# A change to a kernel

A Trainium2 kernel in raw Bass for eight cores. Each change is traced through the code before it is run; then its result is given, and at the end why.

## The inputs

From the reference program:

~~~python
kernel_name = 'mk_seq_postln_d1_jaxref_1024_3e93e3'
~~~

The reference program's inputs, by name, type and shape, before any split over the cores:

~~~text
L0_attn_x: float32 [8, 4096, 1024]
L0_attn_u: float32 [1024]
L0_attn_w: float32 [1024]
L0_attn_tmk: float32 [1024]
L0_attn_tmv: float32 [1024]
L0_attn_tmr: float32 [1024]
L0_attn_Wk: float32 [1024, 1024]
L0_attn_Wv: float32 [1024, 1024]
L0_attn_Wr: float32 [1024, 1024]
L0_attn_Wo: float32 [1024, 1024]
L0_attn_bo: float32 [1024]
L0_ffn_Wr: float32 [8, 1024]
L0_ffn_br: float32 [8]
L0_ffn_W1: float32 [8, 4096, 1024]
L0_ffn_b1: float32 [8, 4096]
L0_ffn_W2: float32 [8, 1024, 4096]
L0_ffn_b2: float32 [8, 1024]
L0_ffn_gamma: float32 [1024]
L0_ffn_beta: float32 [1024]
~~~

## The kernel

This version passes the check below. Parts that the changes do not touch are left out, as marked.

~~~python
import numpy as np
import concourse.bass as bass
import concourse.mybir as mybir
from concourse.bass_utils import run_bass_kernel_spmd
from contextlib import ExitStack
F32 = mybir.dt.float32
BF16 = mybir.dt.bfloat16
U32 = mybir.dt.uint32
AF = mybir.ActivationFunctionType
ALU = mybir.AluOpType
AX = mybir.AxisListType
T = 4096
D = 1024
JD = 8
E = 8
F = 4096
JF = 32
LN_EPS = 1e-5
TC = 512
NCH = T // TC
G8 = NCH * JD
B = 256
NB = (2 * T + E * (B - 1)) // B
REG = T
ID_ROWS = (REG * (E - 1) + (NB - E + 1) * B) // 2
NPAIR = JF // 2
SKIP = 1.0e6
WROWS = NPAIR * 128
NU = T // 256
IDW = 16
C_IO8, C_BASE, C_THR, C_IOB = 0, 8, 16, 32
C_OFFW = C_IOB + NB
C_TOK = C_OFFW + NPAIR
C_PID = C_TOK + T // 128
C_MSK = C_PID + 1
C_BR = C_MSK + 3
NCST = C_BR + E
def const_table():
    p = np.arange(128, dtype=np.float32)[:, None]
    one = np.ones((128, 1), np.float32)
    e = np.arange(E, dtype=np.float32)[None]
    thr = 256.0 * np.arange(16, dtype=np.float32)[None]
    thr[0, 0] = -1.0
    cols = [one * e, one * e * REG, one * thr, one * np.arange(NB, dtype=np.float32)[None],
            p + 128.0 * np.arange(NPAIR, dtype=np.float32)[None],
            p + 128.0 * np.arange(T // 128, dtype=np.float32)[None], p,
            (p == np.arange(3, dtype=np.float32)[None]).astype(np.float32)]
    return np.concatenate(cols, 1).astype(np.float32)
MIX_AT = (0, 2, 1, 2, 1, 2, 0, 0)
Z_AT = {2: 0, 4: 1, 6: 2}
def mix_units(j):
    lo = sum(MIX_AT[:j])
    return range(lo, lo + MIX_AT[j])
def dve_names():
    o = ["carry", "eps", "l32", "onesb", "onesf", "cum0", "x0", "idz", "umw", "n2w", "wmu", "wqbo",
         "bh", "bt", "bm", "bl", "bc1", "bc2", "bo3", "S", "rb"]
    def mix(n, j):
        return [f"xd{n}_{j}", f"mk{n}_{j}", f"mv{n}_{j}", f"mr{n}_{j}"]
    def z(n, tt):
        return [f"rt{n}_{tt}", f"z{n}_{tt}_0", f"z{n}_{tt}_1"]
    for j in range(JD):
        o += mix(0, j)
    o += ["xe0"]
    for s in range(NCH + 2):
        n, m = s - 1, s - 2
        for j in range(JD):
# ... lines 67 to 71 left out
            if j == 1:
                if s + 1 < NCH:
                    o += [f"xe{s + 1}"]
                if m >= 0:
                    o += [f"s4_{m}"]
# ... lines 77 to 115 left out
def act_names():
    o = ["sg0", "ra0", "rb0", "ea0", "eb0"]
    for s in range(NCH + 2):
        n, m = s - 1, s - 2
        for j in range(JD):
            g = s * JD + j
            if 1 <= g <= G8:
                o += [f"ln{g - 1}", f"rc{g - 1}"]
            if g + 1 < G8:
                o += [f"{k}{g + 1}" for k in ("ra", "rb", "ea", "eb")]
            if j == 0 and m >= 0:
                o += [f"sq{m}_3"]
            if j == 1 and m >= 0:
                o += [f"lv{m}", f"rs{m}"]
            if j == 4 and m >= 0:
                o += [f"ex{m}"]
            if 3 <= j <= 6 and m >= 0:
                o += [f"xb{m}_{j - 3}", f"x1_{m}_{j - 3}"]
            if j in (3, 5, 7) and 0 <= n < NCH:
                o += [f"sq{n}_{(j - 3) // 2}"]
            if j == 6 and s + 1 < NCH:
                o += [f"sg{s + 1}"]
    for b in range(NB):
        o += [f"h{b}_{jf}" for jf in range(JF)]
    for i in range(NU + 1):
        u, w = i, i - 1
        if u < NU:
            o += [f"A1_{u}_{k}" for k in range(2)]
        if w >= 0:
            o += [f"A4_{w}_{k}" for k in range(2)]
        if u < NU:
            o += [f"A2_{u}_{k}" for k in range(2)]
        if w >= 0:
            o += [f"A5_{w}_{k}" for k in range(2)]
        if u < NU:
            o += [f"A3_{u}_{k}" for k in range(2)]
        if w >= 0:
            o += [f"A6_{w}_{k}" for k in range(2)]
    return o
O_AFTER = {1: 0, 3: 1, 5: 2, 7: 3}
def pe_names():
    o = ["S", "boq", "xq0"]
    for s in range(NCH + 2):
        n, m = s - 1, s - 2
        for j in range(JD):
            g = s * JD + j
            if s < NCH:
                o += [f"k{g}", f"v{g}", f"r{g}"]
            if j == 0 and s + 1 < NCH:
                o += [f"xq{s + 1}"]
            if j == 5 and m >= 0:
                o += [f"rk{m}"]
            if j in O_AFTER and 0 <= n < NCH:
                o += [f"o{n}_{O_AFTER[j]}"]
        if s == 0:
            o += ["G"]
    o += ["tot", "tp0_0", "tp0_1"]
    for b in range(NB):
        o += [f"a{b}_{c}" for c in range(NPAIR)]
        if b + 1 < NB:
            o += [f"tp{b + 1}_0"]
        o += [f"d{b}_{c}" for c in range(NPAIR // 2)]
        if b + 1 < NB:
            o += [f"tp{b + 1}_1"]
        o += [f"d{b}_{c}" for c in range(NPAIR // 2, NPAIR)]
    return o
def values(order):
    t = {n: i + 1 for i, n in enumerate(order)}
    assert len(t) == len(order)
    return t
DVE = values(dve_names())
ACT = values(act_names())
PE = values(pe_names())
class Count:
    def __init__(self, table, sem):
        self.table, self.sem, self.n = table, sem, 0
    def __call__(self, ins, name):
        self.n += 1
        assert self.table[name] == self.n, (name, self.table[name], self.n)
        ins.then_inc(self.sem, 1)
def build():
    nc = bass.Bass("TRN2", target_bir_lowering=False)
    xH = nc.dram_tensor("xH", [128, JD, T], F32, kind="ExternalInput")
    xR = nc.dram_tensor("xR", [T, D], F32, kind="ExternalInput")
    wkH = nc.dram_tensor("wkH", [128, JD, D], F32, kind="ExternalInput")
    wvH = nc.dram_tensor("wvH", [128, JD, D], F32, kind="ExternalInput")
    wrH = nc.dram_tensor("wrH", [128, JD, D], F32, kind="ExternalInput")
    woH = nc.dram_tensor("woH", [128, JD, D], F32, kind="ExternalInput")
    wonH = nc.dram_tensor("wonH", [128, JD, D], F32, kind="ExternalInput")
    w1R = nc.dram_tensor("w1R", [E * WROWS, JD * 256], F32, kind="ExternalInput")
    w2R = nc.dram_tensor("w2R", [E * WROWS, 2 * D], F32, kind="ExternalInput")
    b1R = nc.dram_tensor("b1R", [E * 128, JF], F32, kind="ExternalInput")
    b2R = nc.dram_tensor("b2R", [E, D], F32, kind="ExternalInput")
    vecsH = nc.dram_tensor("vecsH", [128, 6, JD], F32, kind="ExternalInput")
    gbH = nc.dram_tensor("gbH", [128, 2, D], F32, kind="ExternalInput")
    boH = nc.dram_tensor("boH", [3, D], F32, kind="ExternalInput")
    wqH = nc.dram_tensor("wqH", [128, JD, E], F32, kind="ExternalInput")
    cstH = nc.dram_tensor("cstH", [128, NCST], F32, kind="ExternalInput")
    trH = nc.dram_tensor("trH", [128, 2, 128], F32, kind="ExternalInput")
    outH = nc.dram_tensor("outH", [T, D], F32, kind="ExternalOutput")
    idD = nc.dram_tensor("idD", [ID_ROWS, 2 * IDW], U32)
    x1bD = nc.dram_tensor("x1bD", [T, D], BF16)
    x1D = nc.dram_tensor("x1D", [T, D], F32)
    yD = nc.dram_tensor("yD", [NB * B, D], F32)
    with ExitStack() as stk:
        en = stk.enter_context
        regA = en(nc.sbuf_tensor("regA", [128, 16384], F32))
        regB = en(nc.sbuf_tensor("regB", [128, 18488], F32))
        regC = en(nc.sbuf_tensor("regC", [128, 14848], F32))
        cst = en(nc.sbuf_tensor("cst", [128, NCST], F32))
        vecs = en(nc.sbuf_tensor("vecs", [128, 6, JD], F32))
        dvec = en(nc.sbuf_tensor("dvec", [128, 3, JD], F32))
        wq = en(nc.sbuf_tensor("wq", [128, JD, E], F32))
        wqbo = en(nc.sbuf_tensor("wqbo", [128, JD, E], F32))
        gmat = en(nc.sbuf_tensor("gmat", [128, 2, JD, E], BF16))
        onesb = en(nc.sbuf_tensor("onesb", [128, 128], BF16))
        trid = en(nc.sbuf_tensor("trid", [128, 2, 128], BF16))
        bo3 = en(nc.sbuf_tensor("bo3", [3, D], BF16))
        carry = en(nc.sbuf_tensor("carry", [128, JD, 2], F32))
        epsc = en(nc.sbuf_tensor("epsc", [128, 1], F32))
        l32 = en(nc.sbuf_tensor("l32", [128, 1], F32))
        xqt = en(nc.sbuf_tensor("xqt", [128, 4, 4, E], F32))
        rts = en(nc.sbuf_tensor("rts", [128, 4, E], F32))
        srow = en(nc.sbuf_tensor("srow", [128, 2, E], F32))
        sums = en(nc.sbuf_tensor("sums", [128, 2, 4, 2], F32))
        sqs = en(nc.sbuf_tensor("sqs", [128, 2, 4], F32))
        st = en(nc.sbuf_tensor("st", [128, 6, 4], F32))
        lgt = en(nc.sbuf_tensor("lgt", [128, 4, 4, E], F32))
        mxv = en(nc.sbuf_tensor("mxv", [128, 4, 8], F32))
        mxi = en(nc.sbuf_tensor("mxi", [128, 4, 8], U32))
        ixf = en(nc.sbuf_tensor("ixf", [128, 4, 2], F32))
        ind = en(nc.sbuf_tensor("ind", [128, 2, 32, E], F32))
        indb = en(nc.sbuf_tensor("indb", [128, 4, E], BF16))
        cumb = en(nc.sbuf_tensor("cumb", [128, 5, E], BF16))
        wgt = en(nc.sbuf_tensor("wgt", [128, 2, 32], F32))
        rowf = en(nc.sbuf_tensor("rowf", [128, 2, 32], F32))
        rowu = en(nc.sbuf_tensor("rowu", [128, 2, 2, 4], U32))
        tab = en(nc.sbuf_tensor("tab", [128, 8, E], F32))
        idrow = en(nc.sbuf_tensor("idrow", [128, 2, 4, IDW], U32))
        idt = en(nc.sbuf_tensor("idt", [128, 3, 2 * IDW], U32))
        xidx = en(nc.sbuf_tensor("xidx", [128, NB], U32))
        widx = en(nc.sbuf_tensor("widx", [128, NB, NPAIR], U32))
        bidx = en(nc.sbuf_tensor("bidx", [128, 2, NB], U32))
        yidx = en(nc.sbuf_tensor("yidx", [128, 2, 32], U32))
        b1s = en(nc.sbuf_tensor("b1s", [128, JF], F32))
        cst2 = en(nc.sbuf_tensor("cst2", [128, 2, 2, 8], F32))
        psK = en(nc.psum_tensor("psK", [128, 512], F32))
        psV = [en(nc.psum_tensor(f"psV{i}", [128, 512], F32)) for i in range(2)]
        psR = [en(nc.psum_tensor(f"psR{i}", [128, 512], F32)) for i in range(2)]
        psO = [en(nc.psum_tensor(f"psO{i}", [128, 512], F32)) for i in range(2)]
        psM = en(nc.psum_tensor("psM", [128, 512], F32))
        sm_const = en(nc.semaphore("sm_const"))
        sm_w = [en(nc.semaphore(f"sm_proj{i}_loaded")) for i in range(4)]
        sm_wn = en(nc.semaphore("sm_won_loaded"))
        sm_tr = en(nc.semaphore("sm_trid_loaded"))
        sm_x = en(nc.semaphore("sm_x_loaded"))
        sm_xt = [en(nc.semaphore(f"sm_xtok_loaded{i}")) for i in range(2)]
        sm_x1 = en(nc.semaphore("sm_x1_stored"))
        sm_xb = en(nc.semaphore("sm_x1b_stored"))
        sm_idz = en(nc.semaphore("sm_ids_zeroed"))
        sm_id = [en(nc.semaphore(f"sm_ids_gathered{i}")) for i in range(3)]
        sm_sc = [en(nc.semaphore(f"sm_ids_scattered{i}")) for i in range(2)]
        sm_xg = [en(nc.semaphore(f"sm_rows_gathered{i}")) for i in range(2)]
        sm_b1 = en(nc.semaphore("sm_b1_loaded"))
        sm_b2 = en(nc.semaphore("sm_b2_loaded"))
        sm_w1 = [en(nc.semaphore(f"sm_w1_loaded{c}")) for c in range(NPAIR)]
        sm_w2 = [en(nc.semaphore(f"sm_w2_loaded{c}")) for c in range(NPAIR)]
        sm_y = [en(nc.semaphore(f"sm_y_stored{i}")) for i in range(2)]
        sm_gb = en(nc.semaphore("sm_gamma_loaded"))
        sm_cx = [en(nc.semaphore(f"sm_comb_x1_loaded{i}")) for i in range(3)]
        sm_cy = [en(nc.semaphore(f"sm_comb_y_gathered{i}")) for i in range(3)]
        sm_out = [en(nc.semaphore(f"sm_out_stored{i}")) for i in range(3)]
        sm_dve = en(nc.semaphore("sm_dve_step"))
        sm_act = en(nc.semaphore("sm_act_step"))
        sm_pe = en(nc.semaphore("sm_pe_step"))
        sm_pool = en(nc.semaphore("sm_pool_step"))
        blk = en(nc.Block())
        def carve(reg, off, *shape, dt=F32):
            n = int(np.prod(shape))
            if dt == BF16:
                ap = reg.ap()[:, off:off + n // 2].bitcast(BF16)
            else:
                ap = reg.ap()[:, off:off + n]
            if len(shape) > 1:
                dims = " ".join(f"d{i}" for i in range(len(shape)))
                ap = ap.rearrange(f"p ({dims}) -> p {dims}", **{f"d{i}": k for i, k in enumerate(shape)})
            return ap
        wproj = [carve(regA, 4096 * i, JD, D, dt=BF16) for i in range(4)]
        xch = carve(regB, 0, JD, TC + 1)
        oM = JD * (TC + 1)
        kmix = [carve(regB, oM + 2048 * i, JD, TC, dt=BF16) for i in range(2)]
        vmix = [carve(regB, oM + 4096 + 2048 * i, JD, TC, dt=BF16) for i in range(2)]
        rsig = carve(regB, oM + 8192, JD, TC, dt=BF16)
# ... lines 309 to 313 left out
        xtok = [carve(regC, 4096 + 4096 * i, 4, D) for i in range(2)]
        x1bf = carve(regC, 12288, 4, D, dt=BF16)
# ... lines 316 to 345 left out
        V_U, V_W, V_TMK, V_TMV, V_TMR, V_BO = range(6)
        D_UMW, D_N2W, D_WMU = range(3)
        def vcol(i, j):
            return vecs[:, i, j:j + 1]
        def dcol(i, j):
            return dvec[:, i, j:j + 1]
        psMb = psM.ap().bitcast(BF16).rearrange("p (j c) -> p j c", j=JD)
        def rep(ap, *shape):
            return ap.broadcast_to(list(shape))
        def cc_(lo, n):
            return cst[:, lo:lo + n]
        FB1 = [psK, psV[0], psV[1]]
        FB2 = [psR[0], psR[1], psO[0], psO[1]]
        ALL_CONST = 16 * 4
        @blk.sync
        def _(sp):
            sp.dma_start(xch[:, :, 1:TC + 1], xH.ap()[:, :, 0:TC]).then_inc(sm_x, 16)
            sp.dma_start(vecs[:], vecsH.ap()).then_inc(sm_const, 16)
            sp.dma_start(wq[:], wqH.ap()).then_inc(sm_const, 16)
            sp.dma_start(cst[:], cstH.ap()).then_inc(sm_const, 16)
            sp.dma_start(bof[0:3, :], boH.ap()).then_inc(sm_const, 16)
            for s in range(NCH + 2):
                m = s - 2
                if s + 1 < NCH:
                    sp.wait_ge(sm_act, ACT[f"sg{s}"])
                    t0 = (s + 1) * TC
                    sp.dma_start(xch, xH.ap()[:, :, t0 - 1:t0 + TC]).then_inc(sm_x, 16)
                if s == 0:
                    sp.dma_start(won, wonH.ap()).then_inc(sm_wn, 16)
                    sp.wait_ge(sm_dve, DVE["idz"])
                    idflat = idD.ap().rearrange("(p r) k -> p (r k)", p=128)
                    per = 2 * IDW * ID_ROWS // 128
                    for i, lo in enumerate(range(0, per, 2048)):
                        hi = min(per, lo + 2048)
                        sp.dma_start(idflat[:, lo:hi], idz[:, 0:hi - lo].bitcast(U32)).then_inc(sm_idz, 16)
                if m >= 0:
                    for tt in range(4):
                        sp.wait_ge(sm_act, ACT[f"x1_{m}_{tt}"])
                        r0 = m * TC + tt * 128
                        sp.dma_start(x1bD.ap()[r0:r0 + 128, :], x1bf[:, tt, :]).then_inc(sm_xb, 16)
                        sp.dma_start(x1D.ap()[r0:r0 + 128, :], xtok[m % 2][:, tt, :]).then_inc(sm_x1, 16)
                    sp.wait_ge(sm_x1, 64 * (m + 1))
                if s < NCH:
                    if s < 2:
                        sp.wait_ge(sm_pe, PE["G"])
                    sp.dma_start(xtok[s % 2], xR.ap()[s * TC:(s + 1) * TC, :].rearrange("(t p) d -> p t d", p=128)
                                 ).then_inc(sm_xt[s % 2], 16)
            for b in range(NB):
                for h in range(2):
                    sp.wait_ge(sm_dve, DVE[f"yo{b}_{2 * h + 1}"])
                    sp.dma_start(yD.ap()[b * B + h:(b + 1) * B:2, :], ys[b % 2][h]).then_inc(sm_y[b % 2], 16)
            sp.wait_ge(sm_pe, PE[f"d{NB - 1}_{NPAIR - 1}"])
            sp.dma_start(gambet, gbH.ap()).then_inc(sm_gb, 16)
            def load_x1(u):
                sp.dma_start(cbx[u % 3][:, :, 0, :],
                             x1D.ap()[u * 256:(u + 1) * 256, :].rearrange("(h p) d -> p h d", p=128)
                             ).then_inc(sm_cx[u % 3], 16)
# ... lines 403 to 414 left out
        def _(pool):
            pool.wait_ge(sm_x, 16)
            for i, src in enumerate((wkH, wvH, wrH, woH)):
                pool.dma_start(wproj[i], src.ap()).then_inc(sm_w[i], 16)
                if i == 0:
                    pool.dma_start(trid[:], trH.ap()).then_inc(sm_tr, 16)
# ... lines 421 to 423 left out
            def scatter(n):
                pool.wait_ge(sm_dve, DVE[f"td_{n}"])
                for tt in range(4):
                    for k in range(2):
                        pool.indirect_dma_start(
                            ids, bass.IndirectOffsetOnAxis(rowu[:, n % 2, k, tt:tt + 1], 0),
                            idrow[:, n % 2, tt, :], None).then_inc(sm_sc[n % 2], 16)
            def gather_ids(b):
                if b >= 3:
                    pool.wait_ge(sm_xg[(b - 3) % 2], 32 * ((b - 3) // 2 + 1))
                pool.indirect_dma_start(idt[:, b % 3, :], None, idD.ap(),
                                        bass.IndirectOffsetOnAxis(xidx[:, b:b + 1], 0)).then_inc(sm_id[b % 3], 16)
            def gather_x(b):
                pool.wait_ge(sm_id[b % 3], 16 * (b // 3 + 1))
                if b >= 2:
                    pool.wait_ge(sm_pe, PE[f"tp{b - 2}_1"])
                for h in range(2):
                    pool.indirect_dma_start(
                        xg[b % 2][h], None, x1bD.ap(), bass.IndirectOffsetOnAxis(idt[:, b % 3, IDW * h:IDW * h + 1], 0)
                        ).then_inc(sm_xg[b % 2], 16)
            def gather_b1(b):
                if b:
                    pool.wait_ge(sm_act, ACT[f"h{b - 1}_{JF - 1}"])
                pool.indirect_dma_start(
                    b1s[:], None, b1R.ap(), bass.IndirectOffsetOnAxis(bidx[:, 0, b:b + 1], 0),
                    bounds_check=lim_b1, oob_is_err=False).then_inc(sm_b1, 16)
            def gather_b2(b):
                if b:
                    pool.wait_ge(sm_dve, DVE[f"yo{b - 1}_3"])
                pool.indirect_dma_start(
                    b2t, None, b2R.ap(), bass.IndirectOffsetOnAxis(bidx[:, 1, b:b + 1], 0),
                    bounds_check=lim_b2, oob_is_err=False).then_inc(sm_b2, 16)
            def gather_w1(b, c):
                pool.wait_ge(sm_pe, PE[f"a{b - 1}_{c}"])
                pool.indirect_dma_start(
                    w1f[c], None, w1R.ap(),
                    bass.IndirectOffsetOnAxis(widx[:, b, c:c + 1], 0),
                    bounds_check=lim_w, oob_is_err=False).then_inc(sm_w1[c], 16)
            def gather_w2(b, c):
                pool.wait_ge(sm_pe, PE[f"d{b - 1}_{c}"])
                pool.indirect_dma_start(
                    w2f[c], None, w2R.ap(),
                    bass.IndirectOffsetOnAxis(widx[:, b, c:c + 1], 0),
                    bounds_check=lim_w, oob_is_err=False).then_inc(sm_w2[c], 16)
            pool.wait_ge(sm_idz, 48)
            for n in range(NCH - 1):
                scatter(n)
            pool.wait_ge(sm_dve, DVE[f"w{G8 - 1}"])
# ... lines 472 to 474 left out
            scatter(NCH - 1)
            for i in range(2):
# ... lines 477 to 480 left out
            pool.wait_ge(sm_xb, 64 * NCH)
# ... lines 482 to 500 left out
            def gather_y(u):
                for h in range(2):
                    for k in range(2):
                        pool.indirect_dma_start(
                            cb[u % 3][h][1 + k], None, yD.ap(),
                            bass.IndirectOffsetOnAxis(yidx[:, k, 2 * u + h:2 * u + h + 1], 0)
                            ).then_inc(sm_cy[u % 3], 16)
# ... lines 508 to 521 left out
        def _(v):
            done = Count(DVE, sm_dve)
            def own(name):
                v.wait_ge(sm_dve, DVE[name])
# ... lines 526 to 551 left out
            done(v.scalar_tensor_tensor(bo3[:], bog[0:3], cst[0:3, C_MSK + 2:C_MSK + 3], bof[0:3],
                                        ALU.mult, ALU.add), "bo3")
            v.wait_ge(sm_pe, PE["boq"])
            done(v.tensor_copy(srow[:, 0], psM[:, 0:E]), "S")
            done(v.tensor_add(srow[:, 1], psM[:, E:2 * E], cc_(C_BR, E)), "rb")
            def x_logits(n):
                v.wait_ge(sm_pe, PE[f"xq{n}"])
                done(v.tensor_copy(xqt[:, n % 4], psM[:, 0:4 * E].rearrange("p (t e) -> p t e", t=4)), f"xe{n}")
            def mix(n, j):
                if j == 0:
                    v.wait_ge(sm_x, 16 * (n + 1))
                    if n >= 2:
                        v.wait_ge(sm_pe, PE[f"v{8 * (n - 2) + 7}"])
                d = xdb[j % 2]
                xsh = xch[:, j, 0:TC]
                done(v.tensor_sub(d, xch[:, j, 1:TC + 1], xsh), f"xd{n}_{j}")
                own(f"xd{n}_{j}")
                done(v.scalar_tensor_tensor(kmix[n % 2][:, j, :], d, vcol(V_TMK, j), xsh, ALU.mult, ALU.add),
                     f"mk{n}_{j}")
                done(v.scalar_tensor_tensor(vmix[n % 2][:, j, :], d, vcol(V_TMV, j), xsh, ALU.mult, ALU.add),
                     f"mv{n}_{j}")
                if j == 0:
                    v.wait_ge(sm_pe, PE[f"xq{n}"])
                done(v.scalar_tensor_tensor(xsh, d, vcol(V_TMR, j), xsh, ALU.mult, ALU.add), f"mr{n}_{j}")
            def z_tile(n, tt):
                if tt == 0:
                    v.wait_ge(sm_xt[n % 2], 16 * (n // 2 + 1))
                v.wait_ge(sm_pe, PE[f"o{n}_{tt}"])
                done(v.tensor_copy(rts[:, tt], psM[:, 64 + E * tt:64 + E * (tt + 1)]), f"rt{n}_{tt}")
                for h in range(2):
                    xt = xtok[n % 2][:, tt, h * 512:(h + 1) * 512]
                    done(v.scalar_tensor_tensor(xt, psO[h][:], 1.0, xt, ALU.mult, ALU.add,
                                                accum_out=sums[:, n % 2, tt, h:h + 1]), f"z{n}_{tt}_{h}")
            def lohi(ap, lo):
                return ap[:, lo:lo + 1]
            for j in range(JD):
                mix(0, j)
            x_logits(0)
            for s in range(NCH + 2):
                n, m = s - 1, s - 2
                for j in range(JD):
                    g = s * JD + j
                    if j == 0 and s == 1:
                        v.wait_ge(sm_pe, PE["G"])
                        gps = psM[:, 0:64].rearrange("p (j e) -> p j e", j=JD)
                        done(v.tensor_copy(gmat[:, 0], gps), "gh")
# ... lines 598 to 607 left out
                    if j == 1:
                        if s + 1 < NCH:
                            x_logits(s + 1)
                        if m >= 0:
                            v.wait_ge(sm_act, ACT[f"sq{m}_3"])
                            own(f"s3_{m}")
                            done(v.scalar_tensor_tensor(st[:, 3], sqs[:, m % 2], 1.0 / D, st[:, 2],
                                                        ALU.mult, ALU.subtract), f"s4_{m}")
# ... lines 616 to 618 left out
                    if j == 2 and m >= 0:
                        v.wait_ge(sm_act, ACT[f"rs{m}"])
                        rstd = st[:, 4]
                        done(v.scalar_tensor_tensor(st[:, 5], st[:, 1], -1.0, rstd, ALU.mult, ALU.mult), f"s5_{m}")
                        done(v.tensor_add(lgt[:, 0], rts[:], xqt[:, m % 4]), f"l0_{m}")
# ... lines 624 to 711 left out
            def t1(i):
                return tab[:, i, :]
            def row(ap):
                return ap.rearrange("p (b o) -> p b o", o=1)
# ... lines 716 to 767 left out
            def evict_xt(b, i):
                v.wait_ge(sm_pe, PE[f"tp{b}_{i}"])
                done(v.tensor_copy(xT[b % 2][:, :, i * 128:(i + 1) * 128], psMb), f"xt{b}_{i}")
# ... lines 771 to 798 left out
            def cs_(u, k):
                return cst2[:, u % 2, :, k]
            def stats(u, name, a0, a1):
                done(v.tensor_scalar_mul(cs_(u, 2), cs_(u, a0), 1.0 / D), f"{name}_{u}_0")
                own(f"{name}_{u}_0")
                done(v.tensor_mul(cs_(u, 3), cs_(u, 2), cs_(u, 2)), f"{name}_{u}_1")
                own(f"{name}_{u}_1")
                done(v.scalar_tensor_tensor(cs_(u, 3), cs_(u, a1), 1.0 / D, cs_(u, 3), ALU.mult, ALU.subtract),
                     f"{name}_{u}_2")
            for i in range(NU + 1):
# ... lines 809 to 839 left out
                if u < NU:
                    v.wait_ge(sm_act, ACT[f"A2_{u}_1"])
                    done(v.scalar_tensor_tensor(cs_(u, 7), cs_(u, 2), -1.0, cs_(u, 6), ALU.mult, ALU.mult), f"c3_{u}")
                if w >= 0:
                    v.wait_ge(sm_act, ACT[f"A5_{w}_1"])
                    done(v.scalar_tensor_tensor(cs_(w, 7), cs_(w, 2), -1.0, cs_(w, 6), ALU.mult, ALU.mult), f"c6_{w}")
        @blk.scalar
        def _(a):
            done = Count(ACT, sm_act)
            def own(name):
                a.wait_ge(sm_act, ACT[name])
            def sigmoid(n):
                a.wait_ge(sm_dve, DVE[f"mr{n}_7"])
                if n:
                    a.wait_ge(sm_pe, PE[f"r{8 * n - 1}"])
                done(a.activation(rsig, xch[:, :, 0:TC], AF.Sigmoid), f"sg{n}")
            def evict_k(g):
                a.wait_ge(sm_pe, PE[f"k{g}"])
                if g >= 2:
                    a.wait_ge(sm_dve, DVE[f"w{g - 2}"])
                t, j = jt[g % 2], g % 8
                done(a.activation(t[:, 0], psK[:], AF.Relu, bias=dcol(D_WMU, j), scale=-1.0), f"ra{g}")
                done(a.activation(t[:, 1], psK[:], AF.Relu, bias=dcol(D_UMW, j)), f"rb{g}")
                own(f"ra{g}")
                done(a.activation(t[:, 0], t[:, 0], AF.Exp, scale=-1.0), f"ea{g}")
                own(f"rb{g}")
                done(a.activation(t[:, 1], t[:, 1], AF.Exp, bias=dcol(D_N2W, j), scale=-1.0), f"eb{g}")
            def square(n, tt):
                a.wait_ge(sm_dve, DVE[f"z{n}_{tt}_1"])
                if n or tt:
                    own(f"sq{n - (tt == 0)}_{(tt - 1) % 4}")
                done(a.activation(junk, xtok[n % 2][:, tt, :], AF.Square, accum_out=sqs[:, n % 2, tt:tt + 1]),
                     f"sq{n}_{tt}")
            sigmoid(0)
            a.wait_ge(sm_dve, DVE["bo3"])
            evict_k(0)
            for s in range(NCH + 2):
                n, m = s - 1, s - 2
                for j in range(JD):
# ... lines 879 to 885 left out
                    if g + 1 < G8:
                        evict_k(g + 1)
                    if j == 0 and m >= 0:
                        square(m, 3)
                    if j == 1 and m >= 0:
                        a.wait_ge(sm_dve, DVE[f"s4_{m}"])
                        done(a.activation(st[:, 4], st[:, 3], AF.Ln, bias=epsc[:, 0:1]), f"lv{m}")
                        own(f"lv{m}")
# ... lines 894 to 897 left out
                    if 3 <= j <= 6 and m >= 0:
                        tt = j - 3
                        if tt == 0:
                            a.wait_ge(sm_dve, DVE[f"s5_{m}"])
                            if m:
                                a.wait_ge(sm_xb, 64 * m)
                            else:
                                a.wait_ge(sm_idz, 48)
                        z = xtok[m % 2][:, tt, :]
                        done(a.activation(x1bf[:, tt, :], z, AF.Identity, bias=st[:, 5, tt:tt + 1],
                                          scale=st[:, 4, tt:tt + 1]), f"xb{m}_{tt}")
# ... lines 909 to 914 left out
            for b in range(NB):
                a.wait_ge(sm_b1, 16 * (b + 1))
                for jf in range(JF):
                    c, half = jf // 2, jf % 2
                    a.wait_ge(sm_pe, PE[f"a{b}_{c}"])
                    if b == 0 and jf == 0:
                        a.wait_ge(sm_x1, 64 * NCH)
                    done(a.activation(hT[:, jf, :], FB1[c % 3][:, half * B:(half + 1) * B], AF.Relu,
                                      bias=b1s[:, jf:jf + 1]), f"h{b}_{jf}")
            def square2(u, h, col):
                done(a.activation(cb[u % 3][h][1], cb[u % 3][h][2], AF.Square,
                                  accum_out=cst2[:, u % 2, h, col:col + 1]), f"A{1 if col == 1 else 4}_{u}_{h}")
            def rstd(u, name):
                done(a.activation(cst2[:, u % 2, :, 6], cst2[:, u % 2, :, 3], AF.Ln, bias=epsc[:, 0:1]),
                     f"{name}_{u}_0")
                own(f"{name}_{u}_0")
                done(a.activation(cst2[:, u % 2, :, 6], cst2[:, u % 2, :, 6], AF.Exp, scale=-0.5), f"{name}_{u}_1")
            def norm(u, h, name):
                done(a.activation(cb[u % 3][h][1], cb[u % 3][h][2], AF.Identity,
                                  bias=cst2[:, u % 2, h, 7:8], scale=cst2[:, u % 2, h, 6:7]), f"{name}_{u}_{h}")
# ... lines 935 to 959 left out
        def _(t):
# ... lines 961 to 967 left out
            def x_logits(n):
                t.wait_ge(sm_x, 16 * (n + 1))
                for tt in range(4):
                    for j in range(JD):
                        mm = t.matmul(psM[:, E * tt:E * (tt + 1)], xch[:, j, 1 + tt * 128:1 + (tt + 1) * 128],
                                      wq[:, j, :], start=(j == 0), stop=(j == JD - 1))
                done(mm, f"xq{n}")
            def project(out, w, jE, src):
                for i in range(JD):
                    mm = t.matmul(out, w[:, i, jE * 128:(jE + 1) * 128], src[:, i, :], start=(i == 0),
                                  stop=(i == JD - 1))
                return mm
            def o_tile(n, tt):
                ts = slice(tt * 128, (tt + 1) * 128)
                rt = psM[:, 64 + E * tt:64 + E * (tt + 1)]
                for je in range(JD):
                    lhs = wkvr[n % 2][:, je, ts]
                    for h in range(2):
                        t.matmul(psO[h][:], lhs, wproj[3][:, je, h * 512:(h + 1) * 512], start=(je == 0), stop=False)
                    for k in range(2):
                        last = je == JD - 1 and k == 1
                        t.matmul(rt, lhs, gmat[:, k, je, :], start=(je == 0 and k == 0), stop=last)
                for h in range(2):
                    mm = t.matmul(psO[h][:], onesb[0:3, :], bo3[:, h * 512:(h + 1) * 512], start=False, stop=True)
                done(mm, f"o{n}_{tt}")
            t.wait_ge(sm_dve, DVE["rb"])
            x_logits(0)
            for s in range(NCH + 2):
                n, m = s - 1, s - 2
                for j in range(JD):
                    g = s * JD + j
                    if s < NCH:
# ... lines 1000 to 1003 left out
                        if g:
                            t.wait_ge(sm_act, ACT[f"rb{g - 1}"])
                        done(project(psK[:], wproj[0], j, kmix[s % 2]), f"k{g}")
                        if s == 0 and j == 0:
# ... lines 1008 to 1013 left out
                        if j == 0:
                            t.wait_ge(sm_act, ACT[f"sg{s}"])
                        if g >= 2:
                            t.wait_ge(sm_dve, DVE[f"q{g - 2}"])
                        done(project(psR[g % 2][:], wproj[2], j, rsig), f"r{g}")
                    if j == 0 and s + 1 < NCH:
                        if s == 0:
                            t.wait_ge(sm_dve, DVE["xe0"])
                        elif s == 1:
                            t.wait_ge(sm_dve, DVE["gl"])
                        else:
                            t.wait_ge(sm_dve, DVE[f"rt{m}_3"])
                        x_logits(s + 1)
                    if j == 5 and m >= 0:
                        if m == 0:
                            t.wait_ge(sm_tr, 16)
                        t.wait_ge(sm_dve, DVE[f"cu4_{m}"])
                        t.wait_ge(sm_dve, DVE[f"rt{n}_1" if n < NCH else f"rt{m}_3"])
                        rk = psM[:, 128:160]
                        t.matmul(rk, trid[:, 0, :], indb[:].rearrange("p t e -> p (t e)"), start=True, stop=False)
                        done(t.matmul(rk, onesb[:], cumb[:, 0:4].rearrange("p t e -> p (t e)"), start=False, stop=True),
                             f"rk{m}")
                    if j in O_AFTER and 0 <= n < NCH:
                        tt = O_AFTER[j]
                        if tt == 0:
# ... lines 1039 to 1042 left out
                            if s + 1 < NCH:
                                t.wait_ge(sm_dve, DVE[f"xe{s + 1}"])
                            if n:
                                t.wait_ge(sm_dve, DVE[f"z{n - 1}_3_1"])
                        else:
                            t.wait_ge(sm_dve, DVE[f"z{n}_{tt - 1}_1"])
# ... lines 1049 to 1051 left out
                if s == 0:
                    t.wait_ge(sm_wn, 16)
                    t.wait_ge(sm_dve, DVE["xe1"])
# ... lines 1055 to 1061 left out
            def transposes(b, i):
                if i == 0:
                    t.wait_ge(sm_xg[b % 2], 32 * (b // 2 + 1))
                for j in range(JD):
                    mm = t.transpose(psMb[:, j, :], xg[b % 2][i][:, j * 128:(j + 1) * 128], trid[:, 1, :])
                done(mm, f"tp{b}_{i}")
            def down(b, c):
                t.wait_ge(sm_w2[c], 16 * (b + 1))
                t.wait_ge(sm_act, ACT[f"h{b}_{2 * c + 1}"])
                for jf in (2 * c, 2 * c + 1):
                    for h in range(2):
                        for dh in range(2):
                            mm = t.matmul(FB2[2 * h + dh][:], hT[:, jf, h * 128:(h + 1) * 128],
                                          w2s[c][:, jf % 2, dh * 512:(dh + 1) * 512],
                                          start=(jf == 0), stop=(jf == JF - 1))
                done(mm, f"d{b}_{c}")
# ... lines 1078 to 1107 left out
def _prep_shared(inp):
    f32 = np.float32
    def A(k):
        return np.asarray(inp[k], f32)
    def projH(Wm):
        return np.ascontiguousarray(Wm.T.reshape(JD, 128, D).transpose(1, 0, 2))
# ... lines 1114 to 1132 left out
    d["cstH"] = np.ascontiguousarray(
        np.concatenate([const_table(), np.broadcast_to(A("L0_ffn_br")[None], (128, E))], 1))
# ... lines 1135 to 1152 left out
~~~

## The check

Each version is built for the chip and then run in the instruction-level simulator with its race detector on. The run must end, and the outputs must be finite and agree with the reference within bounds. A version can fail by a data race, a semaphore race, a deadlock, NaN or inf, wrong values, a read of memory that it has not written, or a refusal by the build. The simulator fills memory that was never written with NaN and refuses most reads of bytes that still belong to an earlier tile.

## Change 1, to the kernel above

~~~diff
--- before.py
+++ after.py
@@ -34,7 +34,8 @@
 C_PID = C_TOK + T // 128
 C_MSK = C_PID + 1
 C_BR = C_MSK + 3
-NCST = C_BR + E
+C_EYE = C_BR + E
+NCST = C_EYE + E
 def const_table():
     p = np.arange(128, dtype=np.float32)[:, None]
     one = np.ones((128, 1), np.float32)
@@ -60,7 +61,6 @@
         return [f"rt{n}_{tt}", f"z{n}_{tt}_0", f"z{n}_{tt}_1"]
     for j in range(JD):
         o += mix(0, j)
-    o += ["xe0"]
     for s in range(NCH + 2):
         n, m = s - 1, s - 2
         for j in range(JD):
@@ -69,11 +69,8 @@
                 o += ["gh", "gl"]
             if j == 0 and m >= 0:
                 o += z(m, 3) + [f"s1_{m}", f"s2_{m}", f"s3_{m}"]
-            if j == 1:
-                if s + 1 < NCH:
-                    o += [f"xe{s + 1}"]
-                if m >= 0:
-                    o += [f"s4_{m}"]
+            if j == 1 and m >= 0:
+                o += [f"s4_{m}"]
             if s + 1 < NCH:
                 for u in mix_units(j):
                     o += mix(s + 1, u)
@@ -114,15 +111,19 @@
             o += [f"c6_{w}"]
     return o
 def act_names():
-    o = ["sg0", "ra0", "rb0", "ea0", "eb0"]
+    o = ["xv0", "xe0", "sg0", "ra0", "rb0", "ea0", "eb0"]
     for s in range(NCH + 2):
         n, m = s - 1, s - 2
         for j in range(JD):
             g = s * JD + j
             if 1 <= g <= G8:
                 o += [f"ln{g - 1}", f"rc{g - 1}"]
+            if j == 0 and s + 1 < NCH:
+                o += [f"xv{s + 1}"]
             if g + 1 < G8:
                 o += [f"{k}{g + 1}" for k in ("ra", "rb", "ea", "eb")]
+            if j == 0 and s + 1 < NCH:
+                o += [f"xe{s + 1}"]
             if j == 0 and m >= 0:
                 o += [f"sq{m}_3"]
             if j == 1 and m >= 0:
@@ -130,7 +131,7 @@
             if j == 4 and m >= 0:
                 o += [f"ex{m}"]
             if 3 <= j <= 6 and m >= 0:
-                o += [f"xb{m}_{j - 3}", f"x1_{m}_{j - 3}"]
+                o += [f"x1_{m}_{j - 3}"]
             if j in (3, 5, 7) and 0 <= n < NCH:
                 o += [f"sq{n}_{(j - 3) // 2}"]
             if j == 6 and s + 1 < NCH:
@@ -154,7 +155,7 @@
     return o
 O_AFTER = {1: 0, 3: 1, 5: 2, 7: 3}
 def pe_names():
-    o = ["S", "boq", "xq0"]
+    o = ["S", "boq", "xl0", "xq0"]
     for s in range(NCH + 2):
         n, m = s - 1, s - 2
         for j in range(JD):
@@ -162,6 +163,8 @@
             if s < NCH:
                 o += [f"k{g}", f"v{g}", f"r{g}"]
             if j == 0 and s + 1 < NCH:
+                o += [f"xl{s + 1}"]
+            if j == 1 and s + 1 < NCH:
                 o += [f"xq{s + 1}"]
             if j == 5 and m >= 0:
                 o += [f"rk{m}"]
@@ -271,7 +274,7 @@
         sm_x = en(nc.semaphore("sm_x_loaded"))
         sm_xt = [en(nc.semaphore(f"sm_xtok_loaded{i}")) for i in range(2)]
         sm_x1 = en(nc.semaphore("sm_x1_stored"))
-        sm_xb = en(nc.semaphore("sm_x1b_stored"))
+        sm_xb = [en(nc.semaphore(f"sm_x1b_stored{i}")) for i in range(2)]
         sm_idz = en(nc.semaphore("sm_ids_zeroed"))
         sm_id = [en(nc.semaphore(f"sm_ids_gathered{i}")) for i in range(3)]
         sm_sc = [en(nc.semaphore(f"sm_ids_scattered{i}")) for i in range(2)]
@@ -305,14 +308,13 @@
         oM = JD * (TC + 1)
         kmix = [carve(regB, oM + 2048 * i, JD, TC, dt=BF16) for i in range(2)]
         vmix = [carve(regB, oM + 4096 + 2048 * i, JD, TC, dt=BF16) for i in range(2)]
-        rsig = carve(regB, oM + 8192, JD, TC, dt=BF16)
+        rsig = [carve(regB, oM + 8192, JD, TC, dt=BF16), carve(regC, 12288, JD, TC, dt=BF16)]
         oJ = oM + 8192 + 2048
         jt = [carve(regB, oJ + 3 * TC * i, 3, TC) for i in range(2)]
         oX = oJ + 6 * TC
         xdb = [carve(regB, oX + TC * i, TC) for i in range(2)]
         wkvr = [carve(regC, 2048 * i, JD, TC, dt=BF16) for i in range(2)]
         xtok = [carve(regC, 4096 + 4096 * i, 4, D) for i in range(2)]
-        x1bf = carve(regC, 12288, 4, D, dt=BF16)
         junk = carve(regC, 14336, D, dt=BF16)
         idz = carve(regC, 12288, 2048)
         onesf = carve(regC, 14336, 128)
@@ -345,6 +347,8 @@
         gambet = carve(regB, 12288, 2, D)
         V_U, V_W, V_TMK, V_TMV, V_TMR, V_BO = range(6)
         D_UMW, D_N2W, D_WMU = range(3)
+        xls = widx[:].rearrange("p b c -> p (b c)")[0:E, 0:TC].bitcast(F32)
+        eye = cst[0:E, C_EYE:C_EYE + E]
         def vcol(i, j):
             return vecs[:, i, j:j + 1]
         def dcol(i, j):
@@ -366,11 +370,8 @@
             sp.dma_start(bof[0:3, :], boH.ap()).then_inc(sm_const, 16)
             for s in range(NCH + 2):
                 m = s - 2
-                if s + 1 < NCH:
-                    sp.wait_ge(sm_act, ACT[f"sg{s}"])
-                    t0 = (s + 1) * TC
-                    sp.dma_start(xch, xH.ap()[:, :, t0 - 1:t0 + TC]).then_inc(sm_x, 16)
                 if s == 0:
+                    sp.wait_ge(sm_act, ACT["sg0"])
                     sp.dma_start(won, wonH.ap()).then_inc(sm_wn, 16)
                     sp.wait_ge(sm_dve, DVE["idz"])
                     idflat = idD.ap().rearrange("(p r) k -> p (r k)", p=128)
@@ -382,9 +383,9 @@
                     for tt in range(4):
                         sp.wait_ge(sm_act, ACT[f"x1_{m}_{tt}"])
                         r0 = m * TC + tt * 128
-                        sp.dma_start(x1bD.ap()[r0:r0 + 128, :], x1bf[:, tt, :]).then_inc(sm_xb, 16)
                         sp.dma_start(x1D.ap()[r0:r0 + 128, :], xtok[m % 2][:, tt, :]).then_inc(sm_x1, 16)
                     sp.wait_ge(sm_x1, 64 * (m + 1))
+                    sp.wait_ge(sm_xb[m % 2], 64 * (m // 2 + 1))
                 if s < NCH:
                     if s < 2:
                         sp.wait_ge(sm_pe, PE["G"])
@@ -428,6 +429,11 @@
                         pool.indirect_dma_start(
                             ids, bass.IndirectOffsetOnAxis(rowu[:, n % 2, k, tt:tt + 1], 0),
                             idrow[:, n % 2, tt, :], None).then_inc(sm_sc[n % 2], 16)
+            def store_x1b(n, lo, hi):
+                for tt in range(lo, hi):
+                    pool.wait_ge(sm_act, ACT[f"x1_{n}_{tt}"])
+                    r0 = n * TC + tt * 128
+                    pool.dma_start(x1bD.ap()[r0:r0 + 128, :], xtok[n % 2][:, tt, :]).then_inc(sm_xb[n % 2], 16)
             def gather_ids(b):
                 if b >= 3:
                     pool.wait_ge(sm_xg[(b - 3) % 2], 32 * ((b - 3) // 2 + 1))
@@ -467,18 +473,23 @@
                     bounds_check=lim_w, oob_is_err=False).then_inc(sm_w2[c], 16)
             pool.wait_ge(sm_idz, 48)
             for n in range(NCH - 1):
+                store_x1b(n, 0, 2)
                 scatter(n)
+                store_x1b(n, 2, 4)
             pool.wait_ge(sm_dve, DVE[f"w{G8 - 1}"])
             for c in range(NPAIR):
                 pool.dma_start(w1f[c], w1R.ap()[c * 128:(c + 1) * 128, :]
                                ).then_inc(sm_w1[c], 16)
+            store_x1b(NCH - 1, 0, 2)
             scatter(NCH - 1)
+            store_x1b(NCH - 1, 2, 4)
             for i in range(2):
                 pool.wait_ge(sm_sc[i], 64 * NCH)
             pool.wait_ge(sm_dve, DVE["tb2u"])
             gather_ids(0)
             gather_ids(1)
-            pool.wait_ge(sm_xb, 64 * NCH)
+            for i in range(2):
+                pool.wait_ge(sm_xb[i], 64 * NCH // 2)
             gather_x(0)
             gather_b1(0)
             gather_b2(0)
@@ -554,9 +565,6 @@
             v.wait_ge(sm_pe, PE["boq"])
             done(v.tensor_copy(srow[:, 0], psM[:, 0:E]), "S")
             done(v.tensor_add(srow[:, 1], psM[:, E:2 * E], cc_(C_BR, E)), "rb")
-            def x_logits(n):
-                v.wait_ge(sm_pe, PE[f"xq{n}"])
-                done(v.tensor_copy(xqt[:, n % 4], psM[:, 0:4 * E].rearrange("p (t e) -> p t e", t=4)), f"xe{n}")
             def mix(n, j):
                 if j == 0:
                     v.wait_ge(sm_x, 16 * (n + 1))
@@ -571,7 +579,7 @@
                 done(v.scalar_tensor_tensor(vmix[n % 2][:, j, :], d, vcol(V_TMV, j), xsh, ALU.mult, ALU.add),
                      f"mv{n}_{j}")
                 if j == 0:
-                    v.wait_ge(sm_pe, PE[f"xq{n}"])
+                    v.wait_ge(sm_pe, PE[f"xl{n}"])
                 done(v.scalar_tensor_tensor(xsh, d, vcol(V_TMR, j), xsh, ALU.mult, ALU.add), f"mr{n}_{j}")
             def z_tile(n, tt):
                 if tt == 0:
@@ -586,7 +594,6 @@
                 return ap[:, lo:lo + 1]
             for j in range(JD):
                 mix(0, j)
-            x_logits(0)
             for s in range(NCH + 2):
                 n, m = s - 1, s - 2
                 for j in range(JD):
@@ -605,14 +612,11 @@
                         done(v.tensor_scalar_mul(st[:, 1], st[:, 0], 1.0 / D), f"s2_{m}")
                         own(f"s2_{m}")
                         done(v.tensor_mul(st[:, 2], st[:, 1], st[:, 1]), f"s3_{m}")
-                    if j == 1:
-                        if s + 1 < NCH:
-                            x_logits(s + 1)
-                        if m >= 0:
-                            v.wait_ge(sm_act, ACT[f"sq{m}_3"])
-                            own(f"s3_{m}")
-                            done(v.scalar_tensor_tensor(st[:, 3], sqs[:, m % 2], 1.0 / D, st[:, 2],
-                                                        ALU.mult, ALU.subtract), f"s4_{m}")
+                    if j == 1 and m >= 0:
+                        v.wait_ge(sm_act, ACT[f"sq{m}_3"])
+                        own(f"s3_{m}")
+                        done(v.scalar_tensor_tensor(st[:, 3], sqs[:, m % 2], 1.0 / D, st[:, 2],
+                                                    ALU.mult, ALU.subtract), f"s4_{m}")
                     if s + 1 < NCH:
                         for u in mix_units(j):
                             mix(s + 1, u)
@@ -620,6 +624,7 @@
                         v.wait_ge(sm_act, ACT[f"rs{m}"])
                         rstd = st[:, 4]
                         done(v.scalar_tensor_tensor(st[:, 5], st[:, 1], -1.0, rstd, ALU.mult, ALU.mult), f"s5_{m}")
+                        v.wait_ge(sm_act, ACT[f"xe{m}"])
                         done(v.tensor_add(lgt[:, 0], rts[:], xqt[:, m % 4]), f"l0_{m}")
                         own(f"l0_{m}")
                         done(v.tensor_tensor(lgt[:, 0], lgt[:, 0],
@@ -850,9 +855,22 @@
                 a.wait_ge(sm_act, ACT[name])
             def sigmoid(n):
                 a.wait_ge(sm_dve, DVE[f"mr{n}_7"])
-                if n:
-                    a.wait_ge(sm_pe, PE[f"r{8 * n - 1}"])
-                done(a.activation(rsig, xch[:, :, 0:TC], AF.Sigmoid), f"sg{n}")
+                if n == 1:
+                    a.wait_ge(sm_idz, 48)
+                if n >= 2:
+                    a.wait_ge(sm_pe, PE[f"r{8 * (n - 1) - 1}"])
+                done(a.activation(rsig[n % 2], xch[:, :, 0:TC], AF.Sigmoid), f"sg{n}")
+                if n + 1 < NCH:
+                    own(f"sg{n}")
+                    t0 = (n + 1) * TC
+                    a.dma_start(xch, xH.ap()[:, :, t0 - 1:t0 + TC]).then_inc(sm_x, 16)
+            def x_logits_rows(n):
+                a.wait_ge(sm_pe, PE[f"xl{n}"])
+                done(a.activation(xls, psO[1][0:E, :], AF.Identity), f"xv{n}")
+            def x_logits_tokens(n):
+                a.wait_ge(sm_pe, PE[f"xq{n}"])
+                done(a.activation(xqt[:, n % 4], psM[:, 0:4 * E].rearrange("p (t e) -> p t e", t=4), AF.Identity),
+                     f"xe{n}")
             def evict_k(g):
                 a.wait_ge(sm_pe, PE[f"k{g}"])
                 if g >= 2:
@@ -870,6 +888,8 @@
                     own(f"sq{n - (tt == 0)}_{(tt - 1) % 4}")
                 done(a.activation(junk, xtok[n % 2][:, tt, :], AF.Square, accum_out=sqs[:, n % 2, tt:tt + 1]),
                      f"sq{n}_{tt}")
+            x_logits_rows(0)
+            x_logits_tokens(0)
             sigmoid(0)
             a.wait_ge(sm_dve, DVE["bo3"])
             evict_k(0)
@@ -883,8 +903,12 @@
                         done(a.activation(t[:, 1], t[:, 0], AF.Ln, scale=float(2.0 ** 32)), f"ln{g - 1}")
                         own(f"ln{g - 1}")
                         done(a.activation(t[:, 1], t[:, 1], AF.Exp, bias=l32[:, 0:1], scale=-1.0), f"rc{g - 1}")
+                    if j == 0 and s + 1 < NCH:
+                        x_logits_rows(s + 1)
                     if g + 1 < G8:
                         evict_k(g + 1)
+                    if j == 0 and s + 1 < NCH:
+                        x_logits_tokens(s + 1)
                     if j == 0 and m >= 0:
                         square(m, 3)
                     if j == 1 and m >= 0:
@@ -899,13 +923,7 @@
                         tt = j - 3
                         if tt == 0:
                             a.wait_ge(sm_dve, DVE[f"s5_{m}"])
-                            if m:
-                                a.wait_ge(sm_xb, 64 * m)
-                            else:
-                                a.wait_ge(sm_idz, 48)
                         z = xtok[m % 2][:, tt, :]
-                        done(a.activation(x1bf[:, tt, :], z, AF.Identity, bias=st[:, 5, tt:tt + 1],
-                                          scale=st[:, 4, tt:tt + 1]), f"xb{m}_{tt}")
                         done(a.activation(z, z, AF.Identity, bias=st[:, 5, tt:tt + 1],
                                           scale=st[:, 4, tt:tt + 1]), f"x1_{m}_{tt}")
                     if j in (3, 5, 7) and 0 <= n < NCH:
@@ -967,10 +985,13 @@
                 done(mm, name)
             def x_logits(n):
                 t.wait_ge(sm_x, 16 * (n + 1))
+                for j in range(JD):
+                    mm = t.matmul(psO[1][0:E, :], wq[:, j, :], xch[:, j, 1:TC + 1], start=(j == 0), stop=(j == JD - 1))
+                done(mm, f"xl{n}")
+            def x_logits_tokens(n):
+                t.wait_ge(sm_act, ACT[f"xv{n}"])
                 for tt in range(4):
-                    for j in range(JD):
-                        mm = t.matmul(psM[:, E * tt:E * (tt + 1)], xch[:, j, 1 + tt * 128:1 + (tt + 1) * 128],
-                                      wq[:, j, :], start=(j == 0), stop=(j == JD - 1))
+                    mm = t.matmul(psM[:, E * tt:E * (tt + 1)], xls[:, tt * 128:(tt + 1) * 128], eye, start=True, stop=True)
                 done(mm, f"xq{n}")
             def project(out, w, jE, src):
                 for i in range(JD):
@@ -992,6 +1013,7 @@
                 done(mm, f"o{n}_{tt}")
             t.wait_ge(sm_dve, DVE["rb"])
             x_logits(0)
+            x_logits_tokens(0)
             for s in range(NCH + 2):
                 n, m = s - 1, s - 2
                 for j in range(JD):
@@ -1015,15 +1037,19 @@
                             t.wait_ge(sm_act, ACT[f"sg{s}"])
                         if g >= 2:
                             t.wait_ge(sm_dve, DVE[f"q{g - 2}"])
-                        done(project(psR[g % 2][:], wproj[2], j, rsig), f"r{g}")
+                        done(project(psR[g % 2][:], wproj[2], j, rsig[s % 2]), f"r{g}")
                     if j == 0 and s + 1 < NCH:
+                        if m >= 0:
+                            t.wait_ge(sm_dve, DVE[f"z{m}_3_1"])
+                        x_logits(s + 1)
+                    if j == 1 and s + 1 < NCH:
                         if s == 0:
-                            t.wait_ge(sm_dve, DVE["xe0"])
+                            t.wait_ge(sm_act, ACT["xe0"])
                         elif s == 1:
                             t.wait_ge(sm_dve, DVE["gl"])
                         else:
                             t.wait_ge(sm_dve, DVE[f"rt{m}_3"])
-                        x_logits(s + 1)
+                        x_logits_tokens(s + 1)
                     if j == 5 and m >= 0:
                         if m == 0:
                             t.wait_ge(sm_tr, 16)
@@ -1041,7 +1067,7 @@
                                 t.wait_ge(sm_dve, DVE["gl"])
                             t.wait_ge(sm_dve, DVE[f"w{8 * n + 7}"])
                             if s + 1 < NCH:
-                                t.wait_ge(sm_dve, DVE[f"xe{s + 1}"])
+                                t.wait_ge(sm_act, ACT[f"xe{s + 1}"])
                             if n:
                                 t.wait_ge(sm_dve, DVE[f"z{n - 1}_3_1"])
                         else:
@@ -1051,7 +1077,7 @@
                         o_tile(n, tt)
                 if s == 0:
                     t.wait_ge(sm_wn, 16)
-                    t.wait_ge(sm_dve, DVE["xe1"])
+                    t.wait_ge(sm_act, ACT["xe1"])
                     for je in range(JD):
                         for i in range(JD):
                             mm = t.matmul(psM[:, E * je:E * (je + 1)], won[:, i, je * 128:(je + 1) * 128], wq[:, i, :],
@@ -1131,7 +1157,7 @@
     d["boH"] = np.ascontiguousarray(np.broadcast_to(A("L0_attn_bo")[None], (3, D)))
     d["wqH"] = np.ascontiguousarray(A("L0_ffn_Wr").T.reshape(JD, 128, E).transpose(1, 0, 2))
     d["cstH"] = np.ascontiguousarray(
-        np.concatenate([const_table(), np.broadcast_to(A("L0_ffn_br")[None], (128, E))], 1))
+        np.concatenate([const_table(), np.broadcast_to(A("L0_ffn_br")[None], (128, E)), np.eye(128, E, dtype=f32)], 1))
     k = np.arange(128)
     d["trH"] = np.ascontiguousarray(
         np.stack([(k[:, None] < k[None]).astype(f32), np.eye(128, dtype=f32)], 1))
~~~

### Trace

1. Hunks in order.
- `C_EYE`, `NCST`: `cst` gains 8 fp32 columns.
- Name lists: `xe` moves from DVE to ACT, `xv` is new, `xb` leaves ACT, and PE gains `xl`, with `xq` moved to j=1.
- `sm_xb` becomes two semaphores.
- `rsig` becomes two buffers, the second at regC 12288 in place of `x1bf`.
- `xls` is a view of `widx`; `eye` is a view of `cst`.
- SP loses the `xch` reload and the x1b stores, and gains a wait on `sm_xb[m % 2]`.
- Pool gains `store_x1b`, a casting DMA from `xtok`.
- DVE loses `x_logits`, waits `xl` in `mix`, and waits `xe` before `l0`.
- ACT gains the `xch` reload, `xv` and `xe`.
- PE logits go through `psO[1][0:E]`, then `xls` and `eye`, into `psM`.
- The host appends `np.eye(128, E)`.

2. Counters. ACT calls run rows(0), tokens(0), sigmoid(0), matching `"xv0", "xe0", "sg0"`. In the loop the calls are ln, rc, xv, evict, xe, sq, in the table's order. PE runs `xl0`, `xq0`; then xl after r at j=0, and xq after r at j=1 before `o{n}_0`, again as listed. DVE drops the same names in both places. The counts agree.

3. Constants and space. `cstH` is const_table, then br, then eye, so eye starts at `C_BR + E`. Rows 0..7 hold the identity. Bytes per partition: the three regions take 198,880, and the remaining tensors come to 13,592 with `cst` at 139*4 = 556. The total is 212,472 against about 212,800 (about 208 KiB). Rounding each tensor to 32 bytes adds about 104, so it still fits.

4. Operands. `xl`: stationary `wq[:, j, :]` [128,8], moving 512 fp32, output [8,512] fp32, which is one bank. `xq`: `xls` [8,128] and `eye` [8,8], both from partition 0, output [128,8]. `widx` has 39*16 = 624 words, at least 512, and U32 to F32 keeps the width. ACT reads PSUM and writes SBUF, both allowed. The x1b store casts fp32 to bf16 on GpSimd; the Trainium skill's DMA page ties a cast to SWDGE, which this is. The ACT-issued reload is a plain HWDGE copy.

5. Is `xch` overwritten early? `sg{n}` waits `mr{n}_7`; `mr{n}_0` waited `xl{n}`, the last PE reader. ACT then does `own(f"sg{n}")` before the DMA. All readers are finished. `sm_x` has one load in flight at a time: load 1 follows sg0, load 2 follows sg1, and sg1 needs mixes that waited for 32. No wait can be met by another load's increments.

6. `rsig`. sg2 writes slot 0 after `r{7}`, its last reader in stage 0; sg7 writes slot 1 after r47, the last of stage 5. Slot 1 covers exactly the `idz` words (JD*TC/2 = 2048), and sg1 waits `sm_idz` 48. ID_ROWS is 18432, so per = 4608, giving three DMAs and 48. Does SP reach those before sg1? It needs sg0 and DVE `idz` only. The remaining regC carvings are left out in part; `x1bf` held these words until later than r63 does.

7. `psO[1]`. `xl{s+1}` at stage s waits `z{m}_3_1`, the DVE read of the last o-tile written there (o{s-2}_3 at stage s-1, j=7). At s=0 and 1 no o-tile precedes; the only earlier reader is xv{s}, waited by xq{s}. `o{n}_0` comes after xq{s+1}, whose `t.wait_ge(sm_act, ACT[f"xv{n}"])` covers the ACT read. No two engines meet in the bank.

8. `psM` now has an ACT reader. Could `xe{s+1}` overlap a DVE read or PE write there? xq1 waits xe0; G waits `xe1`; xq2 waits `gl`; xq4 (s=3) waits `rt1_3`. The rk result of the previous stage is used on DVE before that stage's end, by its stage structure, although those lines are partly left out. After xq the next PE write is `o{n}_0`, which waits `ACT[f"xe{s + 1}"]`; rk at j=5 is later still. DVE reads rt only after that o-tile. The bank is serialized.

9. `xls` and `xqt`. xv{s+1} overwrites `xls` after xl{s+1}, and PE completes in program order, so xq{s} has read it; ACT also waited xq{s} for xe{s}. xe4 overwrites `xqt` slot 0, read by l0_0 at stage 2. xq4 waits rt1_3 at stage 3, later on DVE. `widx` gets its real contents in the table phase, which depends on l0_7 and so on xe7. The slots hold.

10. Deadlock in the ACT chain. At g=8s ACT waits xl{s+1}, then evict_k(g+1), then xq{s+1}, and only then runs sq{m}_3.
- xl needs r{8s}, `sm_x` from the load after sg{s} at stage s-1, and z{m}_3_1 at the start of DVE's stage s. None needs ACT beyond rc{8s-1}.
- xq{s+1} sits behind r{8s+1}, which waits `q{8s-1}`. Is q{8s-1} behind `s4_{m}` on DVE, which waits sq{m}_3? evict_k(8s+1) already waits w{8s-1} before sq{m}_3 in the version that passes; w therefore precedes s4. q is the product's earlier step by its use of psR; the exact line is left out.
- v{8s+1}'s wait is left out. k{8s+1} needs rb{8s}, already done.
- First trip: xl1 needs the load after sg0, and xq1 needs r1 with no q wait. It proceeds.

The printed lines show no cycle, though the v wait stays unseen.

11. Stores from `xtok`. Pool for n: two stores, scatter(n) waiting `td_n`, two stores. SP at stage s waits `sm_xb[m % 2]` at 64*(m//2+1): m=0 is 64, m=6 is 256 on slot 0, m=7 is 256 on slot 1. The reload of `xtok` thus follows both reads. Could td_m wait on that reload? The loaded chunk s is first used by z{s}_0 in stage s+1, while rk{m} and the steps of m run in stage m+2 = s. td's line is left out. Chunks n and n+2 share a semaphore, but n+2 stores need the reload that waited n, so counts do not mix.

12. FFN reuse. ACT's h0_0 waits only `sm_x1`, while `xtok` is now also read by Pool DMAs. It waits a0_0 on PE, behind tp0, behind `sm_xg`, and gather_x(0) is issued after `pool.wait_ge(sm_xb[i], 64 * NCH // 2)` = 256 for both. Each semaphore receives 4 chunks * 4 * 16 = 256. The order closes.

13. Values. Logits are the same fp32 sums followed by multiplication by 1 and zeros; x1b is rounded to bf16 once either way. The identity matmuls set start on each group.

14. Weighing. No fault was found. The riskiest new access is the ACT read of `psM` by xe, closed by `t.wait_ge(sm_act, ACT[f"xe{s + 1}"])` ahead of o{n}_0 and by the `rt{m}_3` wait ahead of xq. What remains is unseen waits for v and td. The forecast is that the version passes.

Verdict before the run: it passes the check (chance of passing: 85 in 100).

### Result

The version passed the check. It also gave the right result on a Trainium2 chip.

## Why change 1 passed

A near version failed with a semaphore race:

~~~text
SemaphoreRace: Pool (I-554) increments semaphore 111:sm_x1b_stored from 384 to 400 and is not ordered after SP (I-125)'s wait for it >= 384, which can be met by Pool (I-529) (incremented it to 336), Pool (I-531) (incremented it to 352), Pool (I-550) (incremented it to 368), Pool (I-552) (incremented it to 384) and also by Pool (I-531) (incremented it to 352), Pool (I-550) (incremented it to 368), Pool (I-552) (incremented it to 384) and this update: on hardware the wait may pass after either.
~~~

From that version to this one:

~~~diff
--- before.py
+++ after.py
@@ -275,5 +275,5 @@
         sm_xt = [en(nc.semaphore(f"sm_xtok_loaded{i}")) for i in range(2)]
         sm_x1 = en(nc.semaphore("sm_x1_stored"))
-        sm_xb = en(nc.semaphore("sm_x1b_stored"))
+        sm_xb = [en(nc.semaphore(f"sm_x1b_stored{i}")) for i in range(2)]
         sm_idz = en(nc.semaphore("sm_ids_zeroed"))
         sm_id = [en(nc.semaphore(f"sm_ids_gathered{i}")) for i in range(3)]
@@ -386,5 +386,5 @@
                         sp.dma_start(x1D.ap()[r0:r0 + 128, :], xtok[m % 2][:, tt, :]).then_inc(sm_x1, 16)
                     sp.wait_ge(sm_x1, 64 * (m + 1))
-                    sp.wait_ge(sm_xb, 64 * (m + 1))
+                    sp.wait_ge(sm_xb[m % 2], 64 * (m // 2 + 1))
                 if s < NCH:
                     if s < 2:
@@ -434,5 +434,5 @@
                     pool.wait_ge(sm_act, ACT[f"x1_{n}_{tt}"])
                     r0 = n * TC + tt * 128
-                    pool.dma_start(x1bD.ap()[r0:r0 + 128, :], xtok[n % 2][:, tt, :]).then_inc(sm_xb, 16)
+                    pool.dma_start(x1bD.ap()[r0:r0 + 128, :], xtok[n % 2][:, tt, :]).then_inc(sm_xb[n % 2], 16)
             def gather_ids(b):
                 if b >= 3:
@@ -489,5 +489,6 @@
             gather_ids(0)
             gather_ids(1)
-            pool.wait_ge(sm_xb, 64 * NCH)
+            for i in range(2):
+                pool.wait_ge(sm_xb[i], 64 * NCH // 2)
             gather_x(0)
             gather_b1(0)
~~~

The place most easily broken is the x1b store count that SP waits on before it reloads `xtok`. Pool issues chunk n+1's stores without waiting for SP to pass its wait for chunk n.

In the near version one `sm_xb` served all chunks. At m = 5 SP waited `64 * (m + 1)` = 384. The message's increments to 336, 352, 368 and 384 are chunk 5's four stores, and the one to 400 is chunk 6's first. That store waits only for `ACT[f"x1_{n}_{tt}"]`. Chunk 6's load was issued at s = 6, behind the m = 4 wait, so it does not order the store after the m = 5 wait.

The passing version uses `sm_xb[n % 2]` and waits `64 * (m // 2 + 1)`, which is 192 on slot 1 for m = 5. The next increment of that slot is chunk 7's, and chunk 7's `xtok` load is issued by SP after that wait, so the order follows from the data.

The rule comes from the message: a wait must not be reachable by an increment that is ordered neither after the wait nor after the increments that the wait counts. The Trainium skill's DMA page agrees: one semaphore per in-flight slot. That earlier waits escaped because `evict_k` orders ACT behind `w`, and no `evict_k` remains in stage 8, is likely; parts of that DVE loop are left out.

The trace in hindsight. The forecast was right. Step 11 decided it: "n+2 stores need the reload that waited n, so counts do not mix". The near version had that reload order too, but there chunks n and n+1 also shared the count; the trace did not spell out that hazard.

Recounted: 212,472 bytes, 104 for rounding, three zeroing DMAs for 48, 256 per slot.

Steps 8 (the rank result's reader), 10 (the `v` wait and the line of `q`) and 11 (`td`) rested on left-out lines. The run settles those doubts about deadlock and bank order in the simulator, and the chip run gave the right result.

To carry over. When stores move to a queue that can run a chunk ahead of the waiter, check whether the next chunk's increment can land before the wait is passed without being ordered after the increments that the wait counts; alternating semaphores help only if the next use of a slot is ordered behind that slot's wait or behind the increments that this wait counts.
